# A change to a kernel

A Trainium2 kernel in raw Bass. Each change is traced through the code before it is run; then its result is given, and at the end why.

## The inputs

From the reference program:

~~~python
kernel_name = 'mk_decoder_postln_d1_seqx_r8_6c7853'
~~~

The reference program's inputs, by name, type and shape:

~~~text
x: float32 [32, 64, 256]
ctx_512: float32 [32, 64, 64]
L0_attn_Wq: float32 [256, 256]
L0_attn_bq: float32 [256]
L0_attn_Wk: float32 [256, 256]
L0_attn_bk: float32 [256]
L0_attn_Wv: float32 [256, 256]
L0_attn_bv: float32 [256]
L0_attn_Wo: float32 [256, 256]
L0_attn_bo: float32 [256]
L0_attn_alibi_slopes: float32 [16]
L0_ffn_gate_w: float32 [64, 256]
L0_ffn_w_gate_up: float32 [64, 352, 256]
L0_ffn_w_down: float32 [64, 256, 176]
L0_ffn_ws_gate_up: float32 [704, 256]
L0_ffn_ws_down: float32 [256, 352]
~~~

## The kernel

This version passes the check below. Parts that the changes do not touch are left out, as marked.

~~~python
from contextlib import ExitStack
import concourse.bass as bass
from concourse import mybir
ALU = mybir.AluOpType
ACT = mybir.ActivationFunctionType
AX = mybir.AxisListType.X
F32 = mybir.dt.float32
I32 = mybir.dt.int32
U32 = mybir.dt.uint32
P = 128
D = 256
KC = D // P
B, S = 32, 64
T = B * S
NT = T // P
H, HD = 16, 16
XH, XD, KV = 32, 8, 8
XG = XH // KV
HC = XH // KC
NE, F, TOPK = 64, 176, 6
FH = F // 2
SF = 352
SFC = ((0, 128), (128, 128), (256, 96))
LN_EPS, TOP_EPS = 1e-5, 1e-20
CAP = 30.0
ROW = 272
C_TOK, C_W, C_E = D, D + 1, D + 1 + TOPK
REGION = T + P
PAD_ROW = NE * REGION
NB = 160
WS = 4
WGU, WDN = KC * 2 * F, 2 * D
W_SLOT = WGU + WDN
XS = 4
GROUP = 4
N512 = 512
def wait(eng, sem, value):
    if isinstance(value, int) and value <= 0:
        return
    eng.wait_ge(sem, value)
class Steps:
    def __init__(self, eng, sem, run, total, spare=None):
        self.eng, self.sem, self.base, self.total, self.n = eng, sem, run * total, total, 0
        self.spare = spare
    def then(self, instruction, alone=False):
        self.n += 1
        assert self.n <= self.total
        instruction.then_inc(self.sem, 1)
        self.eng.wait_ge(self.sem, self.base + self.n)
        if alone:
            self.eng.sem_inc(self.spare, 1)
NEWTON = 3
LN_STEPS = 5 + 3 * NEWTON
def norm_steps(nc, steps, row, stats, mv, rstd, tmp, tmpi):
    v = nc.vector
    var = tmp[:, 0:1]
    steps.then(v.bn_stats(stats, row), alone=True)
    steps.then(v.bn_aggr(mv, stats))
    steps.then(v.tensor_scalar(var, mv[:, 1:2], LN_EPS, None, ALU.add))
    steps.then(v.tensor_scalar(tmpi, var.bitcast(I32), 1, None, ALU.arith_shift_right))
    steps.then(v.tensor_scalar(rstd.bitcast(I32), tmpi, -1.0, float(0x5F3759DF), ALU.mult, ALU.add))
    for _ in range(NEWTON):
        steps.then(v.scalar_tensor_tensor(tmp[:, 1:2], rstd, rstd, var, ALU.mult, ALU.mult))
        steps.then(v.tensor_scalar(tmp[:, 1:2], tmp[:, 1:2], -0.5, 1.5, ALU.mult, ALU.add))
        steps.then(v.tensor_tensor(rstd, rstd, tmp[:, 1:2], ALU.mult))
def decoder(nc, x, xT, ctxT, ctx, wqT, wkT, wvT, woT, bq, bk, bv, bo, slopes, gwT, wgu, wdn, wsgu, wsda, wsdb, out):
    with ExitStack() as stack:
        def sb(name, shape, dt=F32):
            return stack.enter_context(nc.sbuf_tensor(name, shape, dt))
        def sem(name):
            return stack.enter_context(nc.semaphore(name))
        rows_d = nc.dram_tensor("rows_d", [PAD_ROW + P, ROW], F32, kind="Internal").ap()
        acc_d = [nc.dram_tensor(f"acc{q}_d", [T + P, D], F32, kind="Internal").ap() for q in range(XS)]
        tab_d = nc.dram_tensor("tab_d", [8, P], F32, kind="Internal").ap()
        tabi_d = nc.dram_tensor("tabi_d", [8, P], I32, kind="Internal").ap()
        ps = stack.enter_context(nc.psum_tensor("ps", [P, 8, N512], F32))
        x_sb = sb("x_sb", [P, NT, ROW])
# ... lines 78 to 81 left out
        kT = reg_qk[:, KC * T:].rearrange("p (c t) -> p c t", c=KC)
        xkey = reg_qk[:, :].rearrange("p (r c h t) -> p r c h t", r=2, c=KC, h=HC)
        NV = NT * H * 2 * (HD + 1)
        reg_v = sb("reg_v", [P, NV])
        v_sb = reg_v[:, :].rearrange("p (i h b e) -> p i h b e", i=NT, h=H, b=2)
        XP = HC * S
        xprob = reg_v[:, 0:4 * XP].rearrange("p (r c n) -> p r c n", r=2, c=KC)
        x2T = reg_v[:, 4 * XP:4 * XP + KC * T].rearrange("p (c t) -> p c t", c=KC)
        NQ = 2 * KC * 8 * P
        reg_q = sb("reg_q", [P, NQ + 2 * KC * P])
        qdiag = reg_q[:, 0:NQ].rearrange("p (r c h t) -> p r c h t", r=2, c=KC, h=8)
        kTr = reg_q[:, NQ:].rearrange("p (r c t) -> p r c t", r=2, c=KC)
        at = [0]
        def carve(n):
            at[0] += n
            return reg_q[:, at[0] - n:at[0]]
# ... lines 98 to 109 left out
        NXV = 2 * KV * 2 * (XD + 1)
        xvr = cbuf[:, 0:2 * NXV].rearrange("p (r b k n) -> p r b k n", r=2, b=2, k=KV)
        x1r = sb("x1r", [P, 2, D])
        x1T = sb("x1T", [P, 2, KC, P])
        xpT = prob
        xval = sb("xval", [P, B, KV, 2, XD + 1])
        NVR = 2 * H * (HD + 1)
        vbuf = sb("vbuf", [P, 2 * NVR])
        vr = vbuf[:, :].rearrange("p (r h n) -> p r h n", r=2, h=H)
        x2r = vbuf[:, 0:2 * D].rearrange("p (r n) -> p r n", r=2)
        x2Tr = vbuf[:, 2 * D:4 * D].rearrange("p (r c t) -> p r c t", r=2, c=KC)
        res = sb("res", [P, 2, D])
# ... lines 122 to 138 left out
        lstats, lmv, lrs = sb("lstats", [P, 6]), sb("lmv", [P, 2]), sb("lrs", [P, 1])
        ltmp, ltmpi, nblki, wsi = sb("ltmp", [P, 2]), sb("ltmpi", [P, 1], I32), sb("nblki", [P, NE], I32), sb("wsi", [P, 2], I32)
# ... lines 141 to 146 left out
        xtmp = reg_q[:, 3 * TOPK * NE:3 * TOPK * NE + D]
# ... lines 148 to 167 left out
        const, vinit, xinit, relc, dinit = sem("const"), sem("vinit"), sem("xinit"), sem("relc"), sem("dinit")
        c_pool, row_in, waited, pool_waited = sem("c_pool"), sem("row_in"), sem("waited"), sem("pool_waited")
        iotas = sem("iotas")
        c_dve = sem("c_dve")
        qk_mm, qk_ev, v_mm, v_ev = sem("qk_mm"), sem("qk_ev"), sem("v_mm"), sem("v_ev")
        qd_in, vr_in = [sem("qd_in0"), sem("qd_in1")], [sem("vr_in0"), sem("vr_in1")]
        sc_mm, biased, tanhed, exped, masked = sem("sc_mm"), sem("biased"), sem("tanhed"), sem("exped"), sem("masked")
        pv_mm, ctx_rec, ctx_n, ctx_t, ctx_ev, o_mm, o_res, o_ln, x1_done = (
            sem(n) for n in ("pv_mm", "ctx_rec", "ctx_n", "ctx_t", "ctx_ev", "o_mm", "o_res", "o_ln", "x1_done"))
        xz, xk_in, xvr_in = sem("xz"), [sem("xk_in0"), sem("xk_in1")], [sem("xvr_in0"), sem("xvr_in1")]
        x1r_in, x1_t, x1_ev = sem("x1r_in"), sem("x1_t"), sem("x1_ev")
        xs_mm, xs_max, xs_sub, xs_exp, xp_t, xp_evd, xp_eva = (
            sem(n) for n in ("xs_mm", "xs_max", "xs_sub", "xs_exp", "xp_t", "xp_evd", "xp_eva"))
        xv_mm, xn_steps, xc_free, x2_done, x2r_in, x2_t, x2_ev, x2T_in = (
            sem(n) for n in ("xv_mm", "xn_steps", "xc_free", "x2_done", "x2r_in", "x2_t", "x2_ev", "x2T_in"))
        lg_mm, lg_in, lg_steps, lg_max, lg_exp, ra_steps, sel_in = (
            sem(n) for n in ("lg_mm", "lg_in", "lg_steps", "lg_max", "lg_exp", "ra_steps", "sel_in"))
        rk_mm, rb_steps, rk_free, slot_in, scat = sem("rk_mm"), sem("rb_steps"), sem("rk_free"), sem("slot_in"), sem("scat")
        tb_cols, tb_t, tb_row, tb_d, tb_in, tb_off, pads, pool_pads = (
# ... lines 187 to 191 left out
            sem(n) for n in ("b_t1", "b_xgT", "b_gu", "b_silu", "b_act", "b_t2", "b_actT", "b_dn", "b_y", "b_meta", "b_w"))
        added = [sem(f"added{q}") for q in range(XS)]
        ac_in, stored = ([sem(f"{n}{q}") for q in range(XS)] for n in ("ac_in", "stored"))
        f_part, f_sum, f_steps, f_aggr, f_newton, f_stat, f_out = (
            sem(n) for n in ("f_part", "f_sum", "f_steps", "f_aggr", "f_newton", "f_stat", "f_out"))
        N_PADS = XS * (T + P) // P + 1 + NE // 2
        LN_N, RA_N, RB_N, XN_N = LN_STEPS, 8, 3, 3 + LN_STEPS
        block = stack.enter_context(nc.Block())
        def tiles(eng, step, ahead, behind):
            lo = 4
            hi = NT - 2 * ((ahead + 1) // 2)
            for i in range(-ahead, lo):
                step(i, i % 2)
            with eng.Fori(lo // 2, hi // 2) as g:
                for r in range(2):
                    step(g * 2 + r, r)
            for i in range(hi, NT + behind):
                step(i, i % 2)
        def there(i, shift=0):
            return not isinstance(i, int) or 0 <= i + shift < NT
        def half(i, r):
            return (i - r) // 2 if isinstance(i, int) else None
        @block.sync
        def _(sp):
# ... lines 216 to 222 left out
            sp.dma_start(sl_sb[:], slopes.to_broadcast([P, H])).then_inc(l_x, 16)
            sp.dma_start(x_sb[:, :, 0:D], x).then_inc(l_x, 16)
            sp.dma_start(bo_sb[:], bo.to_broadcast([P, D])).then_inc(l_x, 16)
            sp.dma_start(wo_sb[:], woT).then_inc(l_wo, 16)
# ... lines 227 to 236 left out
            sp.dma_start(rows_d[PAD_ROW:PAD_ROW + P, :], pad[:]).then_inc(pads, 16)
            sp.wait_ge(v_ev, 2 * NT)
            sp.wait_ge(qk_ev, 4 * KC * 2)
            sp.wait_ge(vinit, 4)
            def q_tile(i, r, n):
                wait(sp, sc_mm, i - 1)
                for h in range(8):
                    p = slice(HD * h, HD * (h + 1))
                    sp.dma_start(qdiag[p, r, :, h, :], qT[p, :, bass.ds(i * P, P)]).then_inc(qd_in[r], 16)
                sp.dma_start(kTr[:, r, :, :], kT[:, :, bass.ds(i * P, P)]).then_inc(qd_in[r], 16)
                wait(sp, pv_mm, i - 1)
                sp.dma_start(vr[:, r, :, :], v_sb[:, bass.ds(i, 1), :, :, :].rearrange("p i h b e -> p (i h) (b e)")).then_inc(vr_in[r], 16)
            for i in range(2):
                q_tile(i, i, 0)
            with sp.Fori(1, NT // 2) as g:
                for r in range(2):
                    q_tile(g * 2 + r, r, g)
            key_rows = ctxT.rearrange("(c k d) t -> k d c t", c=KC, d=XD)
            sp.wait_ge(xz, 1)
            sp.wait_ge(xinit, 4)
            def key_tile(i, r):
                if not (isinstance(i, int) and i < 2):
                    sp.wait_ge(xs_mm, (i - 1) * KC)
                for h in range(HC):
                    sp.dma_start(xkey[XD * h:XD * (h + 1), r, :, h, :],
                                 key_rows[h // XG, :, :, bass.ds(i * P, P)]).then_inc(xk_in[r], 16)
                if not (isinstance(i, int) and i < 2):
                    sp.wait_ge(xv_mm, (i - 1) * KC)
                sp.dma_start(xvr[:, r, :, :, :].rearrange("p b k n -> p b (k n)"),
                             xval[:, bass.ds(i * 2, 2), :, :, :].rearrange("p b k q e -> p b (k q e)")).then_inc(xvr_in[r], 16)
            for i in range(2):
                key_tile(i, i)
            with sp.Fori(1, NT // 2) as g:
                for r in range(2):
                    key_tile(g * 2 + r, r)
            def weights(e, q):
                w = wring[:, q * W_SLOT:(q + 1) * W_SLOT]
                sp.dma_start(w[:, 0:WGU], wgu[bass.ds(e, 1), :, :].rearrange("e p n -> (e p) n")).then_inc(w_in[q], 16)
                sp.dma_start(w[0:FH, WGU:], wdn[bass.ds(e, 1), :, :].rearrange("e p n -> (e p) n")).then_inc(w_in[q], 16)
# ... lines 276 to 291 left out
            with sp.Fori(1, NE // WS) as g:
                for q in range(WS):
# ... lines 294 to 296 left out
                    u = (q + 2) % WS
                    sp.wait_ge(w_in[u], g * 32 if q < 2 else (g + 1) * 32)
                    sp.sem_inc(w_ready, 1)
            for q in range(2, WS):
# ... lines 301 to 304 left out
            def acc_tile(i, q):
                wait(sp, f_sum, i - XS + 1)
                for a in range(XS):
                    sp.dma_start(accl[:, q, a, :], acc_d[a][bass.ds(i * P, P), :]).then_inc(ac_in[q], 16)
# ... lines 309 to 314 left out
        def _(pool):
# ... lines 316 to 318 left out
            g.memset(ones[:], 1.0).then_inc(const, 1)
            pool.wait_ge(c_pool, 2)
            g.affine_select(out=ident[:], in_=ident[:], compare_op=ALU.not_equal, fill=1.0, base=0,
                            pattern=[[-1, P]], channel_multiplier=1).then_inc(const, 1)
# ... lines 323 to 326 left out
            g.iota(bi_i[:], pattern=[[P, 2]], base=0, channel_multiplier=1).then_inc(iotas, 1)
            g.iota(pad[:, C_TOK:C_TOK + 1].bitcast(I32), pattern=[[0, 1]], base=T, channel_multiplier=1).then_inc(c_pool, 1)
            g.memset(pad[:, 0:D], 0.0).then_inc(dinit, 1)
            g.memset(pad[:, C_W:ROW], -1.0).then_inc(dinit, 1)
            pool.wait_ge(c_pool, 3)
            pool.sem_inc(dinit, 1)
            g.iota(x_sb[:, :, C_TOK:C_TOK + 1].bitcast(I32), pattern=[[P, NT], [0, 1]], base=0,
                   channel_multiplier=1).then_inc(xinit, 1)
            g.memset(x_sb[:, :, C_E + TOPK:ROW], 0.0).then_inc(xinit, 1)
            g.memset(xval[:], 0.0).then_inc(c_pool, 1)
            pool.wait_ge(c_pool, 4)
            pool.wait_ge(l_ctx, 32)
            for q in range(2):
                p = slice(q * S, (q + 1) * S)
                g.memset(xval[p, :, :, q, XD:XD + 1], 1.0).then_inc(c_pool, 1)
                g.tensor_copy(xval[p, :, :, q, 0:XD],
                              ctx_st[p, :].rearrange("p (b k d) -> p b k d", b=B, k=KV)).then_inc(xinit, 1)
                pool.wait_ge(c_pool, 5 + q)
                pool.wait_ge(xinit, 3 + q)
            def step(i):
                if there(i, 2):
                    j = i + 2
                    pool.wait_ge(x1_done, j + 1)
                    wait(pool, x1_t, j - 1)
                    g.tensor_copy(x1r[:, j % 2, :], x_sb[:, j, 0:D]).then_inc(x1r_in, 1)
                if there(i):
                    pool.wait_ge(x2_done, i + 1)
                    wait(pool, x2_t, i - 1)
                    g.tensor_copy(x2r[:, i % 2, :], x_sb[:, i, 0:D]).then_inc(x2r_in, 1)
                if there(i, -1):
                    j = i - 1
                    pool.wait_ge(x2_ev, j + 1)
                    g.tensor_copy(x2T[:, :, j * P:(j + 1) * P], x2Tr[:, j % 2, :, :]).then_inc(x2T_in, 1)
                if there(i, -2):
                    j = i - 2
                    pool.wait_ge(slot_in, j + 1)
                    for k in range(TOPK):
                        g.indirect_dma_start(
                            out=rows_d[:, :],
                            out_offset=bass.IndirectOffsetOnAxis(ap=slot[:, 8 * j + k:8 * j + k + 1], axis=0),
                            in_=x_sb[:, j, :], in_offset=None).then_inc(scat, 16)
            for i in range(-2, NT + 2):
                step(i)
            pool.wait_ge(tb_off, 1)
            with pool.Fori(NE // 2, NE) as e:
                at_row = pool.value_load(offi[0:1, bass.ds(e, 1)], min_val=0, max_val=PAD_ROW)
                pool.dma_start(rows_d[bass.ds(at_row, P), :], pad[:]).then_inc(pool_pads, 16)
            pool.wait_ge(pads, 16 * N_PADS)
            def add_block(n, q):
                pool.wait_ge(b_y, n * XS + q + 1)
                wait(pool, added[q], n * 16)
                pool.sem_inc(pool_waited, 1)
                g.indirect_dma_start(
                    out=acc_d[q][:, :], out_offset=bass.IndirectOffsetOnAxis(ap=toks[:, q:q + 1], axis=0),
                    in_=y_sb[:, q, :], in_offset=None, compute_op=ALU.add).then_inc(added[q], 16)
            for q in range(XS):
                add_block(0, q)
# ... lines 384 to 387 left out
        def _(sc):
            a = nc.scalar
            sc.wait_ge(l_wqk, 64)
            for n in range(T // N512):
                for m in range(2 * KC):
# ... lines 393 to 395 left out
                    a.activation(dst[:, c, n * N512:(n + 1) * N512], ps[:, m, :], ACT.Identity,
                                 bias=b[:, c:c + 1]).then_inc(qk_ev, 1)
            def self_step(i, r):
                if there(i, -1):
                    j = i - 1
                    sc.wait_ge(ctx_t, j + 1)
                    wait(sc, o_mm, j - 1)
                    a.activation(ctxnT[:, 1 - r, :].rearrange("p (q b s) -> p b q s", q=2, b=2),
                                 ps[:, 6, 0:D].rearrange("p (b q s) -> p b q s", b=2, q=2), ACT.Copy).then_inc(ctx_ev, 1)
                if there(i, 1):
                    j = i + 1
                    sc.wait_ge(biased, j + 1)
                    a.activation(prob[:, 1 - r, :], prob[:, 1 - r, :], ACT.Tanh,
                                 scale=1.0 / (CAP * HD ** 0.5)).then_inc(tanhed, 1)
                    sc.wait_ge(tanhed, j + 1)
                    a.activation(prob[:, 1 - r, :], prob[:, 1 - r, :], ACT.Exp, scale=CAP).then_inc(exped, 1)
            tiles(sc, self_step, 1, 1)
            def cross_exp(i, r, c):
                sc.wait_ge(xs_sub, i * KC + c + 1)
                a.activation(xprob[:, r, c, :], xprob[:, r, c, :], ACT.Exp, scale=XD ** -0.5).then_inc(xs_exp, 1)
            def cross_evict(i, c):
                sc.wait_ge(xp_t, i * KC + c + 1)
                if not (isinstance(i, int) and i == 0):
                    sc.wait_ge(xv_mm, (i - 1) * KC + c + 1)
                a.activation(xpT[:, c, N512:2 * N512], ps[:, 5, :], ACT.Copy).then_inc(xp_eva, 1)
            def cross_step(i, r):
                if there(i, 1):
                    cross_exp(i + 1, 1 - r, 0)
                if there(i, -1):
                    j = i - 1
                    sc.wait_ge(x2_t, j + 1)
                    wait(sc, x2T_in, j - 1)
                    wait(sc, lg_mm, j - 1)
                    a.activation(x2Tr[:, 1 - r, :, :].rearrange("p c t -> p (c t)"), ps[:, 7, 0:D], ACT.Copy).then_inc(x2_ev, 1)
                if there(i):
                    cross_evict(i, 0)
                if there(i, 1):
                    cross_exp(i + 1, 1 - r, 1)
                if there(i):
                    cross_evict(i, 1)
                if there(i, 2):
                    j = i + 2
                    sc.wait_ge(x1_t, j + 1)
                    if not (isinstance(i, int) and i < 0):
                        sc.wait_ge(xs_mm, (j - 1) * KC)
                    a.activation(x1T[:, r, :, :].rearrange("p c t -> p (c t)"), ps[:, 7, 0:D], ACT.Copy).then_inc(x1_ev, 1)
                if there(i, -1):
                    j = i - 1
                    sc.wait_ge(lg_max, j + 1)
                    a.activation(pexp[:], logit[:], ACT.Exp, bias=lnmax[:, 0:1], accum_out=psum[:]).then_inc(lg_exp, 1)
# ... lines 446 to 456 left out
            sc.wait_ge(pool_pads, 16 * (NE // 2))
            sc.wait_ge(sc_mm, NT)
            def rows_in(b, q):
                at_row = sc.value_load(tab[0:1, bass.ds(b + 2 * P, 1)], min_val=0, max_val=PAD_ROW)
                if not (isinstance(b, int) and b < XS):
                    sc.wait_ge(b_t1, b - XS + 1)
                    sc.wait_ge(b_meta, (b - XS) * 3 + 3)
                sc.dma_start(xg[:, q, :], rows_d[bass.ds(at_row, P), :]).then_inc(xg_in[q], 16)
            for b in range(XS):
                rows_in(b, b)
            def block_step(b, r, q, first=False, more=True, rows=True):
                if not first:
                    sc.wait_ge(b_t2, b + 1)
                    wait(sc, b_dn, b)
                    a.activation(actT[0:FH, r, :], ps[0:FH, 4 + r, 0:2 * P], ACT.Copy).then_inc(b_actT, 1)
                if more:
                    sc.wait_ge(b_gu, b + 2)
                    wait(sc, b_act, b)
                    a.activation(gate[:, 1 - r, :], ps[:, 2 + (1 - r), 0:F], ACT.Silu).then_inc(b_silu, 1)
                if rows and not first:
                    rows_in(b + XS, q)
# ... lines 478 to 485 left out
            def out_tile(g, q):
                i = g * XS + q
                sc.wait_ge(f_stat, g * 2 + 2)
                wait(sc, stored[q], g * 16)
                a.activation(outr[:, q, :], share[:, bass.ds(i, 1), :].rearrange("p i d -> p (i d)"), ACT.Identity,
                             bias=fnm[:, bass.ds(i, 1)], scale=frs[:, bass.ds(i, 1)]).then_inc(f_out, 1)
                sc.wait_ge(f_out, i + 1)
                sc.dma_start(out[:, bass.ds(i, 1), :].rearrange("p i d -> p (i d)"), outr[:, q, :]).then_inc(stored[q], 16)
# ... lines 494 to 501 left out
        def _(pe):
# ... lines 503 to 505 left out
            for n in range(T // N512):
                for m in range(2 * KC):
                    w, c = (wq_sb, wk_sb)[m // KC], m % KC
                    if n:
                        pe.wait_ge(qk_ev, 4 * (n - 1) + m + 1)
                    for k in range(KC):
                        last = mm(ps[:, m, :], w[:, k, c * P:(c + 1) * P], xT_sb[:, k, n * N512:(n + 1) * N512],
# ... lines 513 to 516 left out
                for j in range(GROUP):
                    i = n * GROUP + j
                    if n:
                        pe.wait_ge(v_ev, 2 * (i - GROUP) + 2)
                    for k in range(KC):
                        last = mm(ps[:, 4 + j, 0:D], xT_sb[:, k, i * P:(i + 1) * P], wv_sb[:, k, :],
# ... lines 523 to 525 left out
            pe.wait_ge(l_wo, 16)
            pe.wait_ge(qk_ev, 16)
            pe.wait_ge(v_ev, 2 * NT)
            def self_step(i, r):
                if there(i, -1):
                    j, q = i - 1, 1 - r
                    pe.wait_ge(ctx_n, j + 1)
                    wait(pe, ctx_ev, j)
                    for b in range(2):
                        last = pe.transpose(ps[:, 6, b * P:(b + 1) * P], ctxn[:, q, b * P:(b + 1) * P], ident[:])
                    last.then_inc(ctx_t, 1)
                if there(i, 1):
                    j, q = i + 1, 1 - r
                    pe.wait_ge(qd_in[q], ((j - q) // 2 + 1) * 144 if isinstance(j, int) else (j - q) * 72 + 144)
                    wait(pe, biased, j - 1)
                    for c in range(KC):
                        for b in range(2):
                            t = slice(b * S, (b + 1) * S)
                            last = mm(ps[t, 2 * q + c, :], kTr[:, q, c, t], qdiag[:, q, c, :, t], start=True, stop=True)
                    last.then_inc(sc_mm, 1)
                if there(i, -1):
                    j, q = i - 1, 1 - r
                    pe.wait_ge(ctx_ev, j + 1)
                    wait(pe, o_res, j)
                    for q2 in range(2):
                        last = mm(ps[:, 7, 0:D], ctxnT[:, q, q2 * P:(q2 + 1) * P], wo_sb[:, q2, :],
                                  start=(q2 == 0), stop=(q2 == 1))
                    last.then_inc(o_mm, 1)
                if there(i):
                    pe.wait_ge(vr_in[r], ((i - r) // 2 + 1) * 16 if isinstance(i, int) else (i - r) * 8 + 16)
                    pe.wait_ge(masked, i + 1)
                    wait(pe, ctx_n, i - 1)
                    for h in range(H):
                        last = mm(ps[(h % 2) * S:(h % 2 + 1) * S, 4 + r, (h // 2) * 34:(h // 2 + 1) * 34],
                                  prob[:, r, h * S:(h + 1) * S],
                                  vr[:, r, h, :],
                                  start=True, stop=True)
                    last.then_inc(pv_mm, 1)
            tiles(pe, self_step, 1, 1)
            pe.wait_ge(o_res, NT)
            pe.wait_ge(xinit, 4)
            pe.wait_ge(l_late, 64)
            def scores(i, r, c):
                if c == 0:
                    pe.wait_ge(xk_in[r], ((i - r) // 2 + 1) * 256 if isinstance(i, int) else (i - r) * 128 + 256)
                    pe.wait_ge(x1_ev, i + 1)
                if not (isinstance(i, int) and i == 0):
                    pe.wait_ge(xs_sub, (i - 1) * KC + c + 1)
                for b in range(2):
                    t = slice(b * S, (b + 1) * S)
                    for q in range(2):
                        last = mm(ps[t, 2 * c + q, :], x1T[:, r, c, t], xkey[:, r, c, 8 * q:8 * (q + 1), t],
                                  start=True, stop=True)
                last.then_inc(xs_mm, 1)
            def turn(i, r, c):
                pe.wait_ge(xs_exp, i * KC + c + 1)
                if not (isinstance(i, int) and i == 0 and c == 0):
                    pe.wait_ge(xp_evd, i * KC + c)
                    pe.wait_ge(xp_eva, i * KC + c)
                for n in range(8):
                    last = pe.transpose(ps[:, 4 + n // 4, (n % 4) * P:(n % 4 + 1) * P],
                                        xprob[:, r, c, n * P:(n + 1) * P], ident[:])
                last.then_inc(xp_t, 1)
            def values(i, r, c):
                pe.wait_ge(xp_evd, i * KC + c + 1)
                pe.wait_ge(xp_eva, i * KC + c + 1)
                if c == 0:
                    wait(pe, xc_free, i)
                    pe.wait_ge(xvr_in[r], ((i - r) // 2 + 1) * 16 if isinstance(i, int) else (i - r) * 8 + 16)
                for n in range(8):
                    for b in range(2):
                        k = c * (KV // KC) + n // 2
                        last = mm(ps[b * S:(b + 1) * S, 6, (8 * c + n) * 18:(8 * c + n + 1) * 18],
                                  xpT[:, c, n * P + b * S:n * P + (b + 1) * S],
                                  xvr[:, r, b, k, :],
                                  start=True, stop=True)
                last.then_inc(xv_mm, 1)
            def cross_step(i, r):
                if there(i, 1):
                    scores(i + 1, 1 - r, 0)
                if there(i, -1):
                    j = i - 1
                    pe.wait_ge(x2r_in, j + 1)
                    wait(pe, rk_free, i - 2)
                    wait(pe, x1_ev, i + 2 if not isinstance(i, int) else min(i + 2, NT))
                    for c in range(KC):
                        last = pe.transpose(ps[:, 7, c * P:(c + 1) * P], x2r[:, 1 - r, c * P:(c + 1) * P], ident[:])
                    last.then_inc(x2_t, 1)
                if there(i):
                    turn(i, r, 0)
                if there(i, 1):
                    scores(i + 1, 1 - r, 1)
                if there(i, -1):
                    j = i - 1
                    pe.wait_ge(x2_ev, j + 1)
                    for c in range(KC):
                        last = mm(ps[:, 7, 0:NE], x2Tr[:, 1 - r, c, :], gw_sb[:, c, :], start=(c == 0), stop=(c == KC - 1))
                    last.then_inc(lg_mm, 1)
                if there(i):
                    values(i, r, 0)
                    turn(i, r, 1)
                if there(i, 2):
                    j = i + 2
                    pe.wait_ge(x1r_in, j + 1)
                    wait(pe, lg_in, i)
                    if isinstance(i, int) and i < 1:
                        wait(pe, x1_ev, i + 2)
                    for c in range(KC):
                        last = pe.transpose(ps[:, 7, c * P:(c + 1) * P], x1r[:, r, c * P:(c + 1) * P], ident[:])
                    last.then_inc(x1_t, 1)
                if there(i):
                    values(i, r, 1)
                if there(i, -2):
                    pe.wait_ge(sel_in, i - 1)
                    if there(i, 2):
                        pe.wait_ge(x1_ev, i + 3)
                    elif there(i, -1):
                        pe.wait_ge(lg_in, i)
                    else:
                        pe.wait_ge(rk_free, i - 2)
                    mm(ps[:, 7, 0:NE], tri[:], sel[:, r, :], start=True, stop=True)
                    mm(ps[:, 7, NE:2 * NE], ones[:], sel[:, r, :], start=True, stop=True).then_inc(rk_mm, 1)
# ... lines 648 to 676 left out
            def turn_rows(b, r, q, n):
                pe.wait_ge(xg_in[q], n * 16 + 16)
                for c in range(KC):
                    last = pe.transpose(ps[:, r, c * P:(c + 1) * P], xg[:, q, c * P:(c + 1) * P], ident[:])
                last.then_inc(b_t1, 1)
            def weights_at(b):
                return pe.value_load(tab[0:1, bass.ds(b + 4 * P, 1)], min_val=0, max_val=WS - 1)
            def gate_up(b, r, w_slot):
                pe.wait_ge(b_xgT, b + 1)
                for c in range(KC):
                    last = mm(ps[:, 2 + r, 0:2 * F], xgT[:, r, c * P:(c + 1) * P],
                              wring[:, bass.ds(w_slot * W_SLOT + c * 2 * F, 2 * F)], start=(c == 0), stop=(c == KC - 1))
                last.then_inc(b_gu, 1)
# ... lines 690 to 719 left out
        def _(ve):
# ... lines 721 to 739 left out
            N_CON = con.n
            ve.wait_ge(l_wv, 32)
            for i in range(NT):
                ve.wait_ge(v_mm, i + 1)
                for b in range(2):
                    p = slice(b * S, (b + 1) * S)
                    v.tensor_tensor(v_sb[p, i, :, b, 0:HD], ps[p, 4 + i % GROUP, 0:D].rearrange("p (h e) -> p h e", h=H),
                                    bv_sb[p, :].rearrange("p (h e) -> p h e", h=H), ALU.add).then_inc(v_ev, 1)
            v.tensor_tensor(x_sb[:, :, 0:D], x_sb[:, :, 0:D],
                            bo_sb[:].unsqueeze(1).to_broadcast([P, NT, D]), ALU.add).then_inc(relc, 1)
            ve.wait_ge(relc, 1)
            def self_step(i, r):
                if there(i, 1):
                    j, q = i + 1, 1 - r
                    ve.wait_ge(sc_mm, j + 1)
                    wait(ve, pv_mm, j - 1)
                    v.tensor_tensor(prob[:, q, :].rearrange("p (c n) -> p c n", c=KC), ps[:, 2 * q:2 * q + 2, :],
                                    bias[:].rearrange("p (c h) s -> p c (h s)", c=KC), ALU.add).then_inc(biased, 1)
                if there(i):
                    ve.wait_ge(exped, i + 1)
                    pv = prob[:, r, :].rearrange("p (h s) -> p h s", h=H)
                    v.tensor_tensor(pv, pv, mask[:].unsqueeze(1).to_broadcast([P, H, S]), ALU.mult).then_inc(masked, 1)
                if there(i, -1):
                    j = i - 1
                    ve.wait_ge(o_mm, j + 1)
                    row = x_sb[:, bass.ds(j, 1), 0:D].rearrange("p i d -> p (i d)")
                    v.tensor_tensor(res[:, 0, :], ps[:, 7, 0:D], row, ALU.add).then_inc(o_res, 1)
                    ve.wait_ge(o_res, j + 1)
                    norm_steps(nc, Steps(ve, o_ln, j, LN_N, waited), res[:, 0, :], lstats[:], lmv[:], lrs[:], ltmp[:], ltmpi[:])
                    v.tensor_scalar(row, res[:, 0, :], lmv[:, 0:1], lrs[:, 0:1], ALU.subtract, ALU.mult).then_inc(x1_done, 1)
                    ve.wait_ge(x1_done, j + 1)
                if there(i):
                    ve.wait_ge(pv_mm, i + 1)
                    wait(ve, ctx_t, i - 1)
                    cp = ps[:, 4 + r, 0:8 * 34].rearrange("p (j b e) -> p j b e", j=8, b=2)
                    v.reciprocal(crec[:, r, :, :], cp[:, :, :, HD:HD + 1].rearrange("p j b e -> p j (b e)")).then_inc(ctx_rec, 1)
                    ve.wait_ge(ctx_rec, i + 1)
                    v.tensor_tensor(ctxn[:, r, :].rearrange("p (b j e) -> p j b e", b=2, j=8), cp[:, :, :, 0:HD],
                                    crec[:, r, :, :].unsqueeze(3).to_broadcast([P, 8, 2, HD]), ALU.mult).then_inc(ctx_n, 1)
            tiles(ve, self_step, 1, 1)
            for q in range(2):
                ve.wait_ge(qd_in[q], 144 * (NT // 2))
            v.memset(reg_qk[:], 0.0).then_inc(xz, 1)
            def softmax_in(i, r, c):
                ve.wait_ge(xs_mm, i * KC + c + 1)
                if not (isinstance(i, int) and i < 2):
                    ve.wait_ge(xp_t, (i - 2) * KC + c + 1)
                wait(ve, xs_sub, i * KC + (c - 1))
                s = ps[:, 2 * c:2 * c + 2, :].rearrange("p a (h t) -> p (a h) t", t=S)
                v.tensor_reduce(xmax[:, c, :], s, AX, ALU.max).then_inc(xs_max, 1)
                ve.wait_ge(xs_max, i * KC + c + 1)
                v.tensor_tensor(xprob[:, r, c, :].rearrange("p (h t) -> p h t", t=S), s,
                                xmax[:, c, :].unsqueeze(2).to_broadcast([P, HC, S]), ALU.subtract).then_inc(xs_sub, 1)
            def evict(i, c):
                ve.wait_ge(xp_t, i * KC + c + 1)
                if not (isinstance(i, int) and i == 0):
                    ve.wait_ge(xv_mm, (i - 1) * KC + c + 1)
                v.tensor_copy(xpT[:, c, 0:N512], ps[:, 4, :]).then_inc(xp_evd, 1)
            def cross_step(i, r):
                if there(i, 1):
                    softmax_in(i + 1, 1 - r, 0)
                if there(i):
                    evict(i, 0)
                if there(i, 1):
                    softmax_in(i + 1, 1 - r, 1)
                if there(i, -1):
                    j = i - 1
                    ve.wait_ge(lg_mm, j + 1)
                    wait(ve, lg_exp, j)
                    v.tensor_copy(logit[:], ps[:, 7, 0:NE]).then_inc(lg_in, 1)
                    ve.wait_ge(lg_in, j + 1)
                    v.tensor_reduce(lmax[:], logit[:], AX, ALU.max).then_inc(lg_steps, 1)
                    ve.wait_ge(lg_steps, j + 1)
                    v.tensor_scalar(lnmax[:], lmax[:], -1.0, None, ALU.mult).then_inc(lg_max, 1)
                if there(i):
                    evict(i, 1)
                if there(i, -1):
                    j = i - 1
                    st = Steps(ve, ra_steps, j, RA_N, waited)
                    ve.wait_ge(lg_exp, j + 1)
                    extra = bass.ds(j, 1)
                    st.then(v.reciprocal(prs[:], psum[:]))
# ... lines 822 to 831 left out
                    v.tensor_scalar(x_sb[:, extra, C_W:C_W + TOPK].rearrange("p i d -> p (i d)"), top[:, 0:TOPK],
                                    trec[:, 0:1], None, ALU.mult).then_inc(row_in, 1)
                    ve.wait_ge(row_in, j + 1)
                    v.tensor_reduce(sel[:, 1 - r, :], hot[:, 1 - r, :, :].rearrange("p k e -> p e k"), AX,
                                    ALU.add).then_inc(sel_in, 1)
                if there(i):
                    ve.wait_ge(xv_mm, i * KC + KC)
                    st = Steps(ve, xn_steps, i, XN_N, waited)
                    cx = ps[:, 6, 0:XH * (XD + 1)].rearrange("p (h e) -> p h e", h=XH)
                    row = x_sb[:, bass.ds(i, 1), 0:D].rearrange("p i d -> p (i d)")
                    st.then(v.reciprocal(xrec[:], cx[:, :, XD:XD + 1].rearrange("p h e -> p (h e)")))
                    v.tensor_tensor(xtmp.rearrange("p (h e) -> p h e", h=XH), cx[:, :, 0:XD],
                                    xrec[:].unsqueeze(2).to_broadcast([P, XH, XD]), ALU.mult).then_inc(xc_free, 1)
                    ve.wait_ge(xc_free, i + 1)
                    st.then(v.tensor_tensor(res[:, 1, :], xtmp, row, ALU.add))
                    norm_steps(nc, st, res[:, 1, :], lstats[:], lmv[:], lrs[:], ltmp[:], ltmpi[:])
                    if there(i):
                        if isinstance(i, int):
                            ve.wait_ge(x1r_in, min(i + 1, NT))
                        else:
                            ve.wait_ge(x1r_in, i + 1)
                    st.then(v.tensor_scalar(row, res[:, 1, :], lmv[:, 0:1], lrs[:, 0:1], ALU.subtract, ALU.mult))
                    ve.sem_inc(x2_done, 1)
                if there(i, -2):
                    j = i - 2
                    ve.wait_ge(rk_mm, j + 1)
                    st = Steps(ve, rb_steps, j, RB_N)
                    st.then(v.tensor_tensor(pos[:], ps[:, 7, 0:NE], off[:], ALU.add))
                    v.tensor_tensor(off[:], off[:], ps[:, 7, NE:2 * NE], ALU.add).then_inc(rk_free, 1)
                    ve.wait_ge(rk_free, j + 1)
                    st.then(v.tensor_tensor(hpos, hot[:, r, :, :], pos[:].unsqueeze(1).to_broadcast([P, TOPK, NE]), ALU.mult))
                    st.then(v.tensor_reduce(slotf[:], hpos, AX, ALU.add))
                    v.tensor_copy(slot[:, bass.ds(j * 8, TOPK)], slotf[:]).then_inc(slot_in, 1)
            tiles(ve, cross_step, 2, 2)
            t = Steps(ve, c_dve, 0, 200)
            t.n = N_CON
            t.then(v.tensor_copy(offi, off[0:1, :]))
            ve.sem_inc(tb_off, 1)
            t.then(v.tensor_tensor(nblk, off[:], eo[:], ALU.subtract))
            t.then(v.tensor_scalar(nblk, nblk, float(P - 1), None, ALU.add))
# ... lines 872 to 918 left out
            def copy_rows(b, r):
                ready = ve.value_load(tab[0:1, bass.ds(b + 6 * P, 1)], min_val=1, max_val=NE)
                ve.wait_ge(w_ready, ready)
                ve.wait_ge(b_t1, b + 1)
                v.tensor_copy(xgT[:, r, :], ps[:, r, 0:D]).then_inc(b_xgT, 1)
            def multiply(b, r):
                ve.wait_ge(b_silu, b + 1)
                if not isinstance(b, int) or b >= 2:
                    ve.wait_ge(b_t2, b - 1)
                v.tensor_tensor(act[:, r, :], gate[:, r, :], ps[:, 2 + r, F:2 * F], ALU.mult).then_inc(b_act, 1)
# ... lines 929 to 985 left out
_INS = ["x", "xT", "ctxT", "ctx", "wqT", "wkT", "wvT", "woT", "bq", "bk", "bv", "bo", "slopes", "gwT", "wgu", "wdn",
        "wsgu", "wsda", "wsdb"]
def kernel(x, ctx_512, L0_attn_Wq, L0_attn_bq, L0_attn_Wk, L0_attn_bk, L0_attn_Wv, L0_attn_bv, L0_attn_Wo, L0_attn_bo,
# ... lines 989 to 1015 left out
    for name in _INS:
        a = np.ascontiguousarray(laid[name])
        arrays[f"in_{name}"] = a
        args.append(nc.dram_tensor(f"in_{name}", a.shape, mybir.dt.from_np(a.dtype), kind="ExternalInput").ap())
    args.append(nc.dram_tensor("out_dram", (P, NT, D), F32, kind="ExternalOutput").ap())
# ... lines 1021 to 1024 left out
~~~

## The check

Each version is built for the chip and then run in the instruction-level simulator with its race detector on. The run must end, and the outputs must be finite and agree with the reference within bounds. A version can fail by a data race, a semaphore race, a deadlock, NaN or inf, wrong values, a read of memory that it has not written, or a refusal by the build. The simulator fills memory that was never written with NaN and refuses most reads of bytes that still belong to an earlier tile.

## Change 1, to the kernel above

~~~diff
--- before.py
+++ after.py
@@ -50,19 +50,16 @@
         if alone:
             self.eng.sem_inc(self.spare, 1)
 NEWTON = 3
-LN_STEPS = 5 + 3 * NEWTON
-def norm_steps(nc, steps, row, stats, mv, rstd, tmp, tmpi):
-    v = nc.vector
-    var = tmp[:, 0:1]
-    steps.then(v.bn_stats(stats, row), alone=True)
-    steps.then(v.bn_aggr(mv, stats))
-    steps.then(v.tensor_scalar(var, mv[:, 1:2], LN_EPS, None, ALU.add))
-    steps.then(v.tensor_scalar(tmpi, var.bitcast(I32), 1, None, ALU.arith_shift_right))
-    steps.then(v.tensor_scalar(rstd.bitcast(I32), tmpi, -1.0, float(0x5F3759DF), ALU.mult, ALU.add))
-    for _ in range(NEWTON):
-        steps.then(v.scalar_tensor_tensor(tmp[:, 1:2], rstd, rstd, var, ALU.mult, ALU.mult))
-        steps.then(v.tensor_scalar(tmp[:, 1:2], tmp[:, 1:2], -0.5, 1.5, ALU.mult, ALU.add))
-        steps.then(v.tensor_tensor(rstd, rstd, tmp[:, 1:2], ALU.mult))
+GUESS = 0x5F3759DF
+NEWTON_STEPS = 3 + 2 * NEWTON
+def newton_steps(g, steps, mv, rstd, tmp, tmpi):
+    v = tmp[:, 0:1]
+    steps.then(g.tensor_scalar(v, mv[:, 1:2], LN_EPS, -8192.0 ** 2, ALU.add, ALU.mult))
+    steps.then(g.tensor_scalar(tmpi, v.bitcast(I32), 1, None, ALU.logical_shift_right))
+    steps.then(g.tensor_scalar(rstd.bitcast(I32), tmpi, -1.0, float(GUESS + (1 << 30)), ALU.mult, ALU.add))
+    for grown in (1, 2, 16):
+        steps.then(g.scalar_tensor_tensor(tmp[:, 1:2], rstd, rstd, v, ALU.mult, ALU.mult))
+        steps.then(g.scalar_tensor_tensor(rstd, tmp[:, 1:2], 3.0 * grown ** 2, rstd, ALU.add, ALU.mult))
 def decoder(nc, x, xT, ctxT, ctx, wqT, wkT, wvT, woT, bq, bk, bv, bo, slopes, gwT, wgu, wdn, wsgu, wsda, wsdb, out):
     with ExitStack() as stack:
         def sb(name, shape, dt=F32):
@@ -172,12 +169,14 @@
         qk_mm, qk_ev, v_mm, v_ev = sem("qk_mm"), sem("qk_ev"), sem("v_mm"), sem("v_ev")
         qd_in, vr_in = [sem("qd_in0"), sem("qd_in1")], [sem("vr_in0"), sem("vr_in1")]
         sc_mm, biased, tanhed, exped, masked = sem("sc_mm"), sem("biased"), sem("tanhed"), sem("exped"), sem("masked")
-        pv_mm, ctx_rec, ctx_n, ctx_t, ctx_ev, o_mm, o_res, o_ln, x1_done = (
-            sem(n) for n in ("pv_mm", "ctx_rec", "ctx_n", "ctx_t", "ctx_ev", "o_mm", "o_res", "o_ln", "x1_done"))
+        pv_mm, ctx_rec, ctx_n, ctx_t, ctx_ev, o_mm, o_res, x1_done = (
+            sem(n) for n in ("pv_mm", "ctx_rec", "ctx_n", "ctx_t", "ctx_ev", "o_mm", "o_res", "x1_done"))
+        ln_part, ln_stat, ln_steps, ln_rs = (sem(n) for n in ("ln_part", "ln_stat", "ln_steps", "ln_rs"))
+        kr_in = [sem("kr_in0"), sem("kr_in1")]
         xz, xk_in, xvr_in = sem("xz"), [sem("xk_in0"), sem("xk_in1")], [sem("xvr_in0"), sem("xvr_in1")]
         x1r_in, x1_t, x1_ev = sem("x1r_in"), sem("x1_t"), sem("x1_ev")
-        xs_mm, xs_max, xs_sub, xs_exp, xp_t, xp_evd, xp_eva = (
-            sem(n) for n in ("xs_mm", "xs_max", "xs_sub", "xs_exp", "xp_t", "xp_evd", "xp_eva"))
+        xs_mm, xs_max, xs_sub, xs_exp, xp_t, xp_ev = (
+            sem(n) for n in ("xs_mm", "xs_max", "xs_sub", "xs_exp", "xp_t", "xp_ev"))
         xv_mm, xn_steps, xc_free, x2_done, x2r_in, x2_t, x2_ev, x2T_in = (
             sem(n) for n in ("xv_mm", "xn_steps", "xc_free", "x2_done", "x2r_in", "x2_t", "x2_ev", "x2T_in"))
         lg_mm, lg_in, lg_steps, lg_max, lg_exp, ra_steps, sel_in = (
@@ -195,7 +194,7 @@
         f_part, f_sum, f_steps, f_aggr, f_newton, f_stat, f_out = (
             sem(n) for n in ("f_part", "f_sum", "f_steps", "f_aggr", "f_newton", "f_stat", "f_out"))
         N_PADS = XS * (T + P) // P + 1 + NE // 2
-        LN_N, RA_N, RB_N, XN_N = LN_STEPS, 8, 3, 3 + LN_STEPS
+        RA_N, RB_N, XN_N = 8, 3, 3
         block = stack.enter_context(nc.Block())
         def tiles(eng, step, ahead, behind):
             lo = 4
@@ -243,9 +242,6 @@
                 for h in range(8):
                     p = slice(HD * h, HD * (h + 1))
                     sp.dma_start(qdiag[p, r, :, h, :], qT[p, :, bass.ds(i * P, P)]).then_inc(qd_in[r], 16)
-                sp.dma_start(kTr[:, r, :, :], kT[:, :, bass.ds(i * P, P)]).then_inc(qd_in[r], 16)
-                wait(sp, pv_mm, i - 1)
-                sp.dma_start(vr[:, r, :, :], v_sb[:, bass.ds(i, 1), :, :, :].rearrange("p i h b e -> p (i h) (b e)")).then_inc(vr_in[r], 16)
             for i in range(2):
                 q_tile(i, i, 0)
             with sp.Fori(1, NT // 2) as g:
@@ -260,10 +256,6 @@
                 for h in range(HC):
                     sp.dma_start(xkey[XD * h:XD * (h + 1), r, :, h, :],
                                  key_rows[h // XG, :, :, bass.ds(i * P, P)]).then_inc(xk_in[r], 16)
-                if not (isinstance(i, int) and i < 2):
-                    sp.wait_ge(xv_mm, (i - 1) * KC)
-                sp.dma_start(xvr[:, r, :, :, :].rearrange("p b k n -> p b (k n)"),
-                             xval[:, bass.ds(i * 2, 2), :, :, :].rearrange("p b k q e -> p b (k q e)")).then_inc(xvr_in[r], 16)
             for i in range(2):
                 key_tile(i, i)
             with sp.Fori(1, NT // 2) as g:
@@ -343,13 +335,42 @@
                               ctx_st[p, :].rearrange("p (b k d) -> p b k d", b=B, k=KV)).then_inc(xinit, 1)
                 pool.wait_ge(c_pool, 5 + q)
                 pool.wait_ge(xinit, 3 + q)
+            pool.wait_ge(v_ev, 2 * NT)
+            pool.wait_ge(qk_ev, 4 * KC * 2)
+            def key_value_tile(i, r):
+                if not (isinstance(i, int) and i < 2):
+                    pool.wait_ge(sc_mm, i - 1)
+                    pool.sem_inc(pool_waited, 1)
+                pool.dma_start(kTr[:, r, :, :], kT[:, :, bass.ds(i * P, P)]).then_inc(kr_in[r], 16)
+                if not (isinstance(i, int) and i < 2):
+                    pool.wait_ge(pv_mm, i - 1)
+                    pool.sem_inc(pool_waited, 1)
+                pool.dma_start(vr[:, r, :, :], v_sb[:, bass.ds(i, 1), :, :, :].rearrange("p i h b e -> p (i h) (b e)")).then_inc(vr_in[r], 16)
+            def norm(n):
+                pool.wait_ge(ln_stat, n + 1)
+                newton_steps(g, Steps(pool, ln_steps, n, NEWTON_STEPS), lmv[:], lrs[:], ltmp[:], ltmpi[:])
+                pool.sem_inc(ln_rs, 1)
+            def self_step(i, r):
+                if there(i, 1):
+                    key_value_tile(i + 1, 1 - r)
+                if there(i, -1):
+                    norm(i - 1)
+            tiles(pool, self_step, 1, 1)
+            def cross_values(i):
+                if i >= 2:
+                    pool.wait_ge(xv_mm, (i - 1) * KC)
+                pool.dma_start(xvr[:, i % 2, :, :, :].rearrange("p b k n -> p b (k n)"),
+                               xval[:, 2 * i:2 * i + 2, :, :, :].rearrange("p b k q e -> p b (k q e)")).then_inc(xvr_in[i % 2], 16)
             def step(i):
+                if there(i, 1):
+                    cross_values(i + 1)
                 if there(i, 2):
                     j = i + 2
                     pool.wait_ge(x1_done, j + 1)
                     wait(pool, x1_t, j - 1)
                     g.tensor_copy(x1r[:, j % 2, :], x_sb[:, j, 0:D]).then_inc(x1r_in, 1)
                 if there(i):
+                    norm(NT + i)
                     pool.wait_ge(x2_done, i + 1)
                     wait(pool, x2_t, i - 1)
                     g.tensor_copy(x2r[:, i % 2, :], x_sb[:, i, 0:D]).then_inc(x2r_in, 1)
@@ -365,6 +386,7 @@
                             out=rows_d[:, :],
                             out_offset=bass.IndirectOffsetOnAxis(ap=slot[:, 8 * j + k:8 * j + k + 1], axis=0),
                             in_=x_sb[:, j, :], in_offset=None).then_inc(scat, 16)
+            pool.wait_ge(o_mm, NT)
             for i in range(-2, NT + 2):
                 step(i)
             pool.wait_ge(tb_off, 1)
@@ -417,7 +439,7 @@
                 sc.wait_ge(xp_t, i * KC + c + 1)
                 if not (isinstance(i, int) and i == 0):
                     sc.wait_ge(xv_mm, (i - 1) * KC + c + 1)
-                a.activation(xpT[:, c, N512:2 * N512], ps[:, 5, :], ACT.Copy).then_inc(xp_eva, 1)
+                a.activation(xpT[:, c, :].rearrange("p (a n) -> p a n", a=2), ps[:, 4:6, :], ACT.Copy).then_inc(xp_ev, 1)
             def cross_step(i, r):
                 if there(i, 1):
                     cross_exp(i + 1, 1 - r, 0)
@@ -536,7 +558,8 @@
                     last.then_inc(ctx_t, 1)
                 if there(i, 1):
                     j, q = i + 1, 1 - r
-                    pe.wait_ge(qd_in[q], ((j - q) // 2 + 1) * 144 if isinstance(j, int) else (j - q) * 72 + 144)
+                    pe.wait_ge(qd_in[q], ((j - q) // 2 + 1) * 128 if isinstance(j, int) else (j - q) * 64 + 128)
+                    pe.wait_ge(kr_in[q], ((j - q) // 2 + 1) * 16 if isinstance(j, int) else (j - q) * 8 + 16)
                     wait(pe, biased, j - 1)
                     for c in range(KC):
                         for b in range(2):
@@ -580,15 +603,13 @@
             def turn(i, r, c):
                 pe.wait_ge(xs_exp, i * KC + c + 1)
                 if not (isinstance(i, int) and i == 0 and c == 0):
-                    pe.wait_ge(xp_evd, i * KC + c)
-                    pe.wait_ge(xp_eva, i * KC + c)
+                    pe.wait_ge(xp_ev, i * KC + c)
                 for n in range(8):
                     last = pe.transpose(ps[:, 4 + n // 4, (n % 4) * P:(n % 4 + 1) * P],
                                         xprob[:, r, c, n * P:(n + 1) * P], ident[:])
                 last.then_inc(xp_t, 1)
             def values(i, r, c):
-                pe.wait_ge(xp_evd, i * KC + c + 1)
-                pe.wait_ge(xp_eva, i * KC + c + 1)
+                pe.wait_ge(xp_ev, i * KC + c + 1)
                 if c == 0:
                     wait(pe, xc_free, i)
                     pe.wait_ge(xvr_in[r], ((i - r) // 2 + 1) * 16 if isinstance(i, int) else (i - r) * 8 + 16)
@@ -765,9 +786,10 @@
                     row = x_sb[:, bass.ds(j, 1), 0:D].rearrange("p i d -> p (i d)")
                     v.tensor_tensor(res[:, 0, :], ps[:, 7, 0:D], row, ALU.add).then_inc(o_res, 1)
                     ve.wait_ge(o_res, j + 1)
-                    norm_steps(nc, Steps(ve, o_ln, j, LN_N, waited), res[:, 0, :], lstats[:], lmv[:], lrs[:], ltmp[:], ltmpi[:])
-                    v.tensor_scalar(row, res[:, 0, :], lmv[:, 0:1], lrs[:, 0:1], ALU.subtract, ALU.mult).then_inc(x1_done, 1)
-                    ve.wait_ge(x1_done, j + 1)
+                    ve.sem_inc(waited, 1)
+                    v.bn_stats(lstats[:], res[:, 0, :]).then_inc(ln_part, 1)
+                    ve.wait_ge(ln_part, j + 1)
+                    v.bn_aggr(lmv[:], lstats[:]).then_inc(ln_stat, 1)
                 if there(i):
                     ve.wait_ge(pv_mm, i + 1)
                     wait(ve, ctx_t, i - 1)
@@ -776,9 +798,16 @@
                     ve.wait_ge(ctx_rec, i + 1)
                     v.tensor_tensor(ctxn[:, r, :].rearrange("p (b j e) -> p j b e", b=2, j=8), cp[:, :, :, 0:HD],
                                     crec[:, r, :, :].unsqueeze(3).to_broadcast([P, 8, 2, HD]), ALU.mult).then_inc(ctx_n, 1)
+                if there(i, -1):
+                    j = i - 1
+                    ve.wait_ge(ln_rs, j + 1)
+                    v.tensor_scalar(x_sb[:, bass.ds(j, 1), 0:D].rearrange("p i d -> p (i d)"), res[:, 0, :],
+                                    lmv[:, 0:1], lrs[:, 0:1], ALU.subtract, ALU.mult).then_inc(x1_done, 1)
+                    ve.wait_ge(x1_done, j + 1)
             tiles(ve, self_step, 1, 1)
             for q in range(2):
-                ve.wait_ge(qd_in[q], 144 * (NT // 2))
+                ve.wait_ge(qd_in[q], 128 * (NT // 2))
+                ve.wait_ge(kr_in[q], 16 * (NT // 2))
             v.memset(reg_qk[:], 0.0).then_inc(xz, 1)
             def softmax_in(i, r, c):
                 ve.wait_ge(xs_mm, i * KC + c + 1)
@@ -790,16 +819,9 @@
                 ve.wait_ge(xs_max, i * KC + c + 1)
                 v.tensor_tensor(xprob[:, r, c, :].rearrange("p (h t) -> p h t", t=S), s,
                                 xmax[:, c, :].unsqueeze(2).to_broadcast([P, HC, S]), ALU.subtract).then_inc(xs_sub, 1)
-            def evict(i, c):
-                ve.wait_ge(xp_t, i * KC + c + 1)
-                if not (isinstance(i, int) and i == 0):
-                    ve.wait_ge(xv_mm, (i - 1) * KC + c + 1)
-                v.tensor_copy(xpT[:, c, 0:N512], ps[:, 4, :]).then_inc(xp_evd, 1)
             def cross_step(i, r):
                 if there(i, 1):
                     softmax_in(i + 1, 1 - r, 0)
-                if there(i):
-                    evict(i, 0)
                 if there(i, 1):
                     softmax_in(i + 1, 1 - r, 1)
                 if there(i, -1):
@@ -811,8 +833,6 @@
                     v.tensor_reduce(lmax[:], logit[:], AX, ALU.max).then_inc(lg_steps, 1)
                     ve.wait_ge(lg_steps, j + 1)
                     v.tensor_scalar(lnmax[:], lmax[:], -1.0, None, ALU.mult).then_inc(lg_max, 1)
-                if there(i):
-                    evict(i, 1)
                 if there(i, -1):
                     j = i - 1
                     st = Steps(ve, ra_steps, j, RA_N, waited)
@@ -843,15 +863,9 @@
                     v.tensor_tensor(xtmp.rearrange("p (h e) -> p h e", h=XH), cx[:, :, 0:XD],
                                     xrec[:].unsqueeze(2).to_broadcast([P, XH, XD]), ALU.mult).then_inc(xc_free, 1)
                     ve.wait_ge(xc_free, i + 1)
-                    st.then(v.tensor_tensor(res[:, 1, :], xtmp, row, ALU.add))
-                    norm_steps(nc, st, res[:, 1, :], lstats[:], lmv[:], lrs[:], ltmp[:], ltmpi[:])
-                    if there(i):
-                        if isinstance(i, int):
-                            ve.wait_ge(x1r_in, min(i + 1, NT))
-                        else:
-                            ve.wait_ge(x1r_in, i + 1)
-                    st.then(v.tensor_scalar(row, res[:, 1, :], lmv[:, 0:1], lrs[:, 0:1], ALU.subtract, ALU.mult))
-                    ve.sem_inc(x2_done, 1)
+                    st.then(v.tensor_tensor(res[:, 1, :], xtmp, row, ALU.add), alone=True)
+                    st.then(v.bn_stats(lstats[:], res[:, 1, :]))
+                    v.bn_aggr(lmv[:], lstats[:]).then_inc(ln_stat, 1)
                 if there(i, -2):
                     j = i - 2
                     ve.wait_ge(rk_mm, j + 1)
@@ -862,6 +876,12 @@
                     st.then(v.tensor_tensor(hpos, hot[:, r, :, :], pos[:].unsqueeze(1).to_broadcast([P, TOPK, NE]), ALU.mult))
                     st.then(v.tensor_reduce(slotf[:], hpos, AX, ALU.add))
                     v.tensor_copy(slot[:, bass.ds(j * 8, TOPK)], slotf[:]).then_inc(slot_in, 1)
+                if there(i):
+                    ve.wait_ge(ln_rs, i + (NT + 1))
+                    ve.wait_ge(x1r_in, min(i + 1, NT) if isinstance(i, int) else i + 1)
+                    v.tensor_scalar(x_sb[:, bass.ds(i, 1), 0:D].rearrange("p i d -> p (i d)"), res[:, 1, :],
+                                    lmv[:, 0:1], lrs[:, 0:1], ALU.subtract, ALU.mult).then_inc(x2_done, 1)
+                    ve.wait_ge(x2_done, i + 1)
             tiles(ve, cross_step, 2, 2)
             t = Steps(ve, c_dve, 0, 200)
             t.n = N_CON
~~~

### Trace

**Step 1. The hunks in order.**
- Helper: `norm_steps` and `LN_STEPS` go; `newton_steps` on GpSimd arrives with `NEWTON_STEPS` = 9. It touches `lmv`, `lrs`, `ltmp`, `ltmpi`.
- Semaphores: `o_ln`, `xp_evd`, `xp_eva` go; `ln_part`, `ln_stat`, `ln_steps`, `ln_rs`, `kr_in[2]`, `xp_ev` arrive. `XN_N` becomes 3.
- sync: the `kTr`, `vr` and `xvr` loads are removed.
- pool: `key_value_tile`, `norm`, `self_step`, `cross_values`, and a wait on `o_mm`.
- scalar: one eviction of banks 4 and 5 into `xpT[:, c, :]`.
- tensor: `qd_in` at 128 per tile, `kr_in` at 16, and waits on `xp_ev`.
- vector: statistics only, then the apply after `ln_rs`; `evict` removed; the x2 apply moved behind the rank block.

**Step 2. Newton arithmetic.** Is the rescaled recurrence right? v = -(var+eps)·2^26. Its sign bit is set, so the logical shift gives 2^30 + (bits of |v|)/2. Multiplying by -1 and adding GUESS + 2^30 gives GUESS - bits/2, the usual guess for 1/sqrt(|v|). For var = 1, |v| = 2^26 has bits 0x4C800000; half is 0x26400000, and the guess is about 1/8192. fp32 granularity near 2.7e9 is 256, a relative error far below that of the guess itself.

Round 1 gives y(3 - y²|v|), or 2y. Round 2: (12 - 4)·2y = 16y. Round 3: (768 - 256)·16y = 8192y. The product 8192/(8192·sqrt(var+eps)) is the wanted value. Steps: 3 + 6 = 9, equal to `NEWTON_STEPS`.

**Step 3. Operands on GpSimd.** All are SBUF [P,1] tensors, fp32 or int32 views; none is PSUM. Each step is followed by `self.eng.wait_ge`, so read-after-write between Q7 instructions is covered. The Trainium skill ("GPSIMD Engine Reference") names elementwise work as slow there, not illegal; it does not say whether the int32 shift or the two-op form is accepted. This stays a small build risk.

**Step 4. kr_in and qd_in counts.** Eight q loads make 8·16 = 128. Tile 0: 128 and 16. Tile 2, slot 0: 2·64+128 = 256 and 2·8+16 = 32. Tile 15, slot 1: 14·64+128 = 1024 and 14·8+16 = 128. The final vector waits are 128·8 and 16·8, the same numbers. Could two loads share `kr_in[r]` in flight? Load i waits `sc_mm` ≥ i-1, so tile i-2 was consumed, and the tensor engine had waited for its full 16. `vr` is closed likewise by `pv_mm` ≥ i-1.

**Step 5. Trips of the pool loop.** `tiles(pool, self_step, 1, 1)` runs i = -1..3, then 4..13 in Fori, then 14..16. Loads are 0..15 and norms 0..15. Load 4 is at i = 3 (int, waits 3); load 5 is at g=2, r=0 and waits 4.

**Step 6. Sources of the new pool loads.** `kT` comes from the scalar engine, covered by `qk_ev` ≥ 16. `v_sb` data is covered by `v_ev` ≥ 32. But sync waited `vinit` ≥ 4, and the pool does not. Who writes the zero and one columns? The `vinit` writers are among the left-out lines. If they are vector memsets ahead of the `v_ev` writes, the strict FIFO of that queue puts them before `v_ev` reaches 32. If they are on another engine, the pool has no printed wait on `vinit` itself. This is left open as the main race suspicion.

**Step 7. Single-slot statistics.** Can `lmv` or `lrs` be overwritten early? Vector: `bn_aggr` increments `ln_stat`, the pool reads `lmv` and writes `lrs`, `ln_rs` rises after the last awaited step, the apply reads both, then `ve.wait_ge(x1_done, j + 1)`. The next `bn_stats` follows that wait, and the pool's next write follows the next `ln_stat`. In cross the closing line is `ve.wait_ge(x2_done, i + 1)`. `ln_stat` counts 16 self, then NT+i+1; `ln_rs` i+17 matches `norm(NT + i)`. `res[:, 0]` and `res[:, 1]` are rewritten only after those waits.

**Step 8. Deadlock in self.** At step i the pool's kTr(i+1) needs sc_mm ≥ i, from tensor step i-2. vr(i+1) needs pv_mm ≥ i, from the end of tensor step i-1. norm(i-1) needs o_mm(i-1), in tensor step i ahead of pv(i), whose vr was issued one pool step earlier. Vector waits pv_mm ≥ i+1 before ln_rs, and pv(i) needs `masked`, already issued, and not ln_rs. No cycle. The pool also waits `l_ctx` 32 before this loop; that load is in left-out lines.

**Step 9. xvr.** `cross_values(i)` for i ≥ 2 waits `xv_mm` ≥ 2(i-1), so tiles through i-2 are done. The target lies in `cbuf`, whose other views are left out; `pool.wait_ge(o_mm, NT)` precedes the first load and follows the attention work by tensor, with its vector and scalar inputs. `xval` was written and awaited through `xinit` 4 on this queue.

**Step 10. Eviction.** Source is [P, 2, 512], destination 1024 columns as [P, 2, 512]; the Trainium skill ("ScalarE: Activation LUTs") allows 4K free elements from PSUM. turn(i,c) waits xp_ev ≥ 2i+c, the previous eviction. values waits one more. Overwriting `xpT[:, c]` waits xv_mm ≥ 2(i-1)+c+1. Vector no longer touches banks 4 and 5 here.

**Step 11. Cross order.** Does the later x2 apply close a cycle? Vector step i first needs rk_mm ≥ i-1, from the end of tensor step i. That matmul needs sel_in ≥ i-1 from vector step i-1, and x1_ev ≥ i+3, from scalar step i, needing x1r_in ≥ i+3. Pool step i copies row i+2 ahead of norm(NT+i), so it does not wait for vector step i's apply. The pool enters step i after slot_in for tile i-3, from vector step i-1. x2r_in ≥ i is asked only in tensor step i, after pool step i-1. At i = 0 and 1 there is no rank block; at i = 16, 17 no apply. No cycle.

**Step 12. Step counts.** Cross: reciprocal, add, bn_stats = 3 = `XN_N`. The spare `waited` is given. `x1r_in` ≥ i+1 still guards overwriting the row. Partly left-out parts (block_step, cross_step, finish, finish_group, kernel) could use a removed name; no printed line does.

**Step 13. Weighing.** No printed line yields a fault. The riskiest new access is the pool's read of `v_sb`, closed by `pool.wait_ge(v_ev, 2 * NT)` if the constant columns are vector writes. Second comes the int32 shift on GpSimd. The forecast is a pass, with a race as the leading alternative.

Verdict before the run: it passes the check (chance of passing: 77 in 100).

### Result

The version was refused by the build.

~~~text
AssertionError: tensor_scalar on nc.gpsimd: op0=logical_shift_right and op1=bypass must each be one of bypass, add, subtract, mult, max, min, is_equal, is_gt, is_ge, is_le, is_lt, the Pool engine's TENSOR_SCALAR op set (neuron-cc: NCC_IXCG966 "Instruction engine check failed (Pool)"; a bit-vector op pair is a Vector-engine-only form there, NCC_IBIR766). not_equal and the bit-vector ops run on nc.vector.tensor_scalar; divide, pow, mod and abs_max on neither engine's tensor_scalar
  line 203, in tiles: step(i, i % 2)
  line 357, in self_step: norm(i - 1)
  line 351, in norm: newton_steps(g, Steps(pool, ln_steps, n, NEWTON_STEPS), lmv[:], lrs[:], ltmp[:], ltmpi[:])
  line 58, in newton_steps: steps.then(g.tensor_scalar(tmpi, v.bitcast(I32), 1, None, ALU.logical_shift_right))
~~~

## Trying a fix

The message refuses op0=logical_shift_right with op1=bypass in `tensor_scalar` on `nc.gpsimd`: Pool's set has add, subtract, mult, max, min and comparisons, no shift. The change moved the Newton steps from vector to Pool and brought the shift along in `newton_steps`; Step 3 only left this open as a risk. A repair must halve the bits with an allowed op. Read as int32, negative `v` is -2^31 + bits(|v|), so multiplying by 0.5 gives -2^30 + bits/2, not the shift's 2^30 + bits/2. Multiplying by -1.0 gives 2^30 - bits/2, hence the constant must become GUESS - 2^30. Mending both lines keeps the work on Pool and all 9 steps. The other printed Pool `tensor_scalar` lines use only add and mult.

~~~diff
--- before.py
+++ after.py
@@ -56,6 +56,6 @@
     v = tmp[:, 0:1]
     steps.then(g.tensor_scalar(v, mv[:, 1:2], LN_EPS, -8192.0 ** 2, ALU.add, ALU.mult))
-    steps.then(g.tensor_scalar(tmpi, v.bitcast(I32), 1, None, ALU.logical_shift_right))
-    steps.then(g.tensor_scalar(rstd.bitcast(I32), tmpi, -1.0, float(GUESS + (1 << 30)), ALU.mult, ALU.add))
+    steps.then(g.tensor_scalar(tmpi, v.bitcast(I32), 0.5, None, ALU.mult))
+    steps.then(g.tensor_scalar(rstd.bitcast(I32), tmpi, -1.0, float(GUESS - (1 << 30)), ALU.mult, ALU.add))
     for grown in (1, 2, 16):
         steps.then(g.scalar_tensor_tensor(tmp[:, 1:2], rstd, rstd, v, ALU.mult, ALU.mult))
~~~

Both ops are now in the listed Pool set, and the guess is the same up to fp32 rounding of integers below 2^30, at most some tens of units, which three Newton rounds absorb. Semaphore counts stay unchanged. The build stopped early, so it may have hidden a refusal of `scalar_tensor_tensor` on Pool, or a race on `v_sb`, whose `vinit` wait the Pool loads lack. These weigh more than the new arithmetic; a pass remains likelier. Chance of passing: 72 in 100.

The patched version was refused by the build.

~~~text
ValueError: I-733: Engine Pool is invalid for TensorScalarPtr instruction. Must be DVE. A scalar_tensor_tensor runs only on the Vector engine (DVE), and the compiler refuses the program. Use nc.vector.scalar_tensor_tensor
  line 203, in tiles: step(i, i % 2)
  line 357, in self_step: norm(i - 1)
  line 351, in norm: newton_steps(g, Steps(pool, ln_steps, n, NEWTON_STEPS), lmv[:], lrs[:], ltmp[:], ltmpi[:])
  line 61, in newton_steps: steps.then(g.scalar_tensor_tensor(tmp[:, 1:2], rstd, rstd, v, ALU.mult, ALU.mult))
~~~

### A second try, on top of the first

The first fault is gone: both bit-guess lines built, and the next line in `newton_steps` shows a fault they hid. Message I-733 says that a `scalar_tensor_tensor` runs on the Vector engine only; the change issues it on Pool through `g`. Each of the three rounds has two such lines, and the message names only the first. A repair has to form the same products from Pool-legal ops: square `rstd`, multiply by `v`, add 3.0 * grown ** 2 as an immediate, multiply by `rstd`. That is four awaited steps a round, so `NEWTON_STEPS` becomes 3 + 4 * 3 = 15, or the assertion in `Steps` fails. Moving the rounds back to vector would undo the change. The `vinit` wait that sync held before its `v_sb` load, lost in the move, is also restored on Pool.

~~~diff
--- before.py
+++ after.py
@@ -52,5 +52,5 @@
 NEWTON = 3
 GUESS = 0x5F3759DF
-NEWTON_STEPS = 3 + 2 * NEWTON
+NEWTON_STEPS = 3 + 4 * NEWTON
 def newton_steps(g, steps, mv, rstd, tmp, tmpi):
     v = tmp[:, 0:1]
@@ -59,6 +59,8 @@
     steps.then(g.tensor_scalar(rstd.bitcast(I32), tmpi, -1.0, float(GUESS - (1 << 30)), ALU.mult, ALU.add))
     for grown in (1, 2, 16):
-        steps.then(g.scalar_tensor_tensor(tmp[:, 1:2], rstd, rstd, v, ALU.mult, ALU.mult))
-        steps.then(g.scalar_tensor_tensor(rstd, tmp[:, 1:2], 3.0 * grown ** 2, rstd, ALU.add, ALU.mult))
+        steps.then(g.tensor_tensor(tmp[:, 1:2], rstd, rstd, ALU.mult))
+        steps.then(g.tensor_tensor(tmp[:, 1:2], tmp[:, 1:2], v, ALU.mult))
+        steps.then(g.tensor_scalar(tmp[:, 1:2], tmp[:, 1:2], 3.0 * grown ** 2, None, ALU.add))
+        steps.then(g.tensor_tensor(rstd, rstd, tmp[:, 1:2], ALU.mult))
 def decoder(nc, x, xT, ctxT, ctx, wqT, wkT, wvT, woT, bq, bk, bv, bo, slopes, gwT, wgu, wdn, wsgu, wsda, wsdb, out):
     with ExitStack() as stack:
@@ -336,4 +338,5 @@
                 pool.wait_ge(c_pool, 5 + q)
                 pool.wait_ge(xinit, 3 + q)
+            pool.wait_ge(vinit, 4)
             pool.wait_ge(v_ev, 2 * NT)
             pool.wait_ge(qk_ev, 4 * KC * 2)
~~~

No `scalar_tensor_tensor` is left in the Pool helper, the three rounds compute the same values, and 3 + 12 = 15 matches the new total, so `ln_steps` keeps its base for each of the 32 runs. Every step is still awaited. The added `vinit` wait asks only for what sync already awaits. What remains is a fault past the build: a race in the moved loads or a deadlock, neither seen in the printed lines. Chance of passing: 77 in 100.

The patched version passed the check.

The run confirms that the build accepts the new Pool ops, that 15 steps match the total, and that the values and order hold in the simulator; it was not run on a chip. The patch cures both refusals and keeps Newton on Pool, at six more awaited steps per norm. The `vinit` wait was not tested alone; its need rests on left-out writers, and "restored" means added on Pool, since sync keeps its own.

## Why change 1 failed

Two rules of the compiler decide the case, and both come from the messages: Pool's `tensor_scalar` takes no shift, and a `scalar_tensor_tensor` is a Vector-only instruction. The second refusal was hidden behind the first, because the build stops at the first bad instruction of `newton_steps`. Before the change, `norm_steps` issued both kinds through `v = nc.vector`, where they are legal.

On a chip. The build refuses this version, so no program exists and nothing reaches a chip.

The trace in hindsight. Step 3 reached the right place and passed over it. It called the int32 shift and the two-op form "a small build risk"; step 13 ranked the shift second, behind a doubt about `v_sb`. Step 3 raised the question for the shift and left it unanswered; neither step asked whether `scalar_tensor_tensor` is allowed on the Pool engine at all. The printed code held a warning: the old helper kept both the shift and `scalar_tensor_tensor` on `nc.vector`, and no printed GpSimd instruction used either, so the diff itself introduced the new pairings. The two-op `tensor_scalar` form was accepted.

Step 2 checked only the arithmetic, of the shift and of the three rounds; that arithmetic holds. Step 13's "No printed line yields a fault" is false: the line with `ALU.logical_shift_right` is refused, and after it the first line with `g.scalar_tensor_tensor`. Step 6 left the order of the `vinit` writes open. The patched version adds that wait and passed, so the runs neither confirm nor dismiss the suspicion.

To carry over. When a helper moves from `nc.vector` to `nc.gpsimd`, check that every instruction in it exists on the Pool engine, and every ALU op against Pool's set for that instruction: `scalar_tensor_tensor` is refused there, and so are shifts and other bit-vector ops in `tensor_scalar`.
